# A change to a kernel

A Trainium2 kernel in raw Bass for eight cores. Each change is traced through the code before it is run; then its result is given, and at the end why.

## The inputs

From the reference program:

~~~python
kernel_name = 'mk_rec_standalone_d1_rec_r8_338394'
_drawn_inputs = setup_inputs
def setup_inputs(seed: int=0):
    np.random.seed(seed)
    _w = jnp.asarray
    def _rec_inputs():
        import jax
        import jax.numpy as jnp
        _rk = jax.random.key(seed)
        r_dense_features = -0.000520686 + 1.00062 * jax.random.normal(jax.random.fold_in(_rk, 1), (2048, 512), jnp.float32)
        r_sparse_features = jax.random.randint(jax.random.fold_in(_rk, 2), (26, 2048, 50), 0, 12500, jnp.int32)
        return (r_dense_features, r_sparse_features)
    r_dense_features, r_sparse_features = _rec_inputs()
    def _L0_rec_setup():
        import jax, jax.numpy as jnp
        import numpy as np
        NUM_TABLES = 26
        NUM_EMB = 12500
        EMB_DIM = 64
        DENSE_DIM = 512
        BATCH = 512
        BAG = 50
        HIDDEN_OUT = 512
        def _mlp(x, w1, b1, w2, b2):
            h = jax.nn.relu(x @ w1.T + b1)
            return jax.nn.relu(h @ w2.T + b2)
        key = jax.random.key(seed)
        ks = jax.random.split(key, 12)
        dense_features = jax.random.normal(ks[0], (BATCH, DENSE_DIM), dtype=jnp.float32)
        sparse_features = jax.random.randint(ks[1], (NUM_TABLES, BATCH, BAG), 0, NUM_EMB, dtype=jnp.int64)
        emb_tables = jax.random.normal(ks[2], (NUM_TABLES, NUM_EMB, EMB_DIM), dtype=jnp.float32) * 0.01
        d_w1 = jax.random.normal(ks[3], (DENSE_DIM, DENSE_DIM), dtype=jnp.float32) * (1.0 / np.sqrt(DENSE_DIM))
        d_b1 = jnp.zeros((DENSE_DIM,), dtype=jnp.float32)
        d_w2 = jax.random.normal(ks[4], (EMB_DIM, DENSE_DIM), dtype=jnp.float32) * (1.0 / np.sqrt(DENSE_DIM))
        d_b2 = jnp.zeros((EMB_DIM,), dtype=jnp.float32)
        feat_dim = EMB_DIM * NUM_TABLES + EMB_DIM
        o_w1 = jax.random.normal(ks[5], (HIDDEN_OUT, feat_dim), dtype=jnp.float32) * (1.0 / np.sqrt(feat_dim))
        o_b1 = jnp.zeros((HIDDEN_OUT,), dtype=jnp.float32)
        o_w2 = jax.random.normal(ks[6], (1, HIDDEN_OUT), dtype=jnp.float32) * (1.0 / np.sqrt(HIDDEN_OUT))
        o_b2 = jnp.zeros((1,), dtype=jnp.float32)
        return dict(dense_features=dense_features, sparse_features=sparse_features, emb_tables=emb_tables, d_w1=d_w1, d_b1=d_b1, d_w2=d_w2, d_b2=d_b2, o_w1=o_w1, o_b1=o_b1, o_w2=o_w2, o_b2=o_b2)
    _L0_rec_all = _L0_rec_setup()
    _L0_rec_in = {k: v for k, v in _L0_rec_all.items() if k in ('emb_tables', 'd_w1', 'd_b1', 'd_w2', 'd_b2', 'o_w1', 'o_b1', 'o_w2', 'o_b2')}
    del _L0_rec_all
    return {'r_dense_features': r_dense_features, 'r_sparse_features': r_sparse_features, 'L0_rec_emb_tables': _L0_rec_in['emb_tables'], 'L0_rec_d_w1': _L0_rec_in['d_w1'], 'L0_rec_d_b1': _L0_rec_in['d_b1'], 'L0_rec_d_w2': _L0_rec_in['d_w2'], 'L0_rec_d_b2': _L0_rec_in['d_b2'], 'L0_rec_o_w1': _L0_rec_in['o_w1'], 'L0_rec_o_b1': _L0_rec_in['o_b1'], 'L0_rec_o_w2': _L0_rec_in['o_w2'], 'L0_rec_o_b2': _L0_rec_in['o_b2']}
def setup_inputs(seed=0):
    import zlib
    import numpy as np
    out = dict(_drawn_inputs(seed))
    spreads = {'L0_rec_d_b1': (0.0, 0.1), 'L0_rec_d_b2': (0.0, 0.1), 'L0_rec_o_b1': (0.0, 0.1)}
    factors = {}
    for name, (base, spread) in spreads.items():
        noise = np.random.default_rng([zlib.crc32(name.encode()), seed]).standard_normal(out[name].shape)
        drawn = base * np.exp(spread * noise) if base else spread * noise
        out[name] = jnp.asarray(drawn.astype(out[name].dtype))
    for name, factor in factors.items():
        out[name] = (out[name] * factor).astype(out[name].dtype)
    return out
~~~

## The kernel

This version passes the check below.

~~~python
from contextlib import ExitStack
import numpy as np
import concourse.bass as bass
import concourse.mybir as mybir
P = 128
ALU = mybir.AluOpType
ACT = mybir.ActivationFunctionType
AXX = mybir.AxisListType.X
F32 = mybir.dt.float32
F32R = mybir.dt.float32r
BF16 = mybir.dt.bfloat16
U8 = mybir.dt.uint8
U16 = mybir.dt.uint16
I32 = mybir.dt.int32
CORES = 8
NT, NV, D = 26, 12500, 64
ROWS, BAG = 2048, 50
DI, HID = 512, 512
NB = ROWS // CORES
UNITS = NB // P
GATHERED = 3
NS = NT - GATHERED
LOW = -(-NV // P)
NVP = P * LOW
BL = 14
BLOCKS = LOW // BL
PLANES = 2
ROW_BLOCK = 7
ROW_BLOCKS = LOW // ROW_BLOCK
PAIRS = NB // 2
HALF = 64
IDX_ROWS = HALF + BAG
K1 = IDX_ROWS + 1
ONES = float(np.uint32(0x3F803F80).view(np.float32))
SHIFTS = float(np.uint32(0x4B004B00).view(np.float32))
PAD = 1 << 14
SECOND = 256.0
CP = 8
CC = 2 * CP
CHUNKS = PAIRS // CP
IDX_TABLES = 2
STRIDE = 128
SLOTS = 2
HALF_CHUNKS = 2
HPAIRS = HALF_CHUNKS * CP
ROUNDS = CHUNKS // HALF_CHUNKS
HIGHS = 4
LOWS = 3
PIECES = ((0, 2), (2, 4), (4, 7))
DENSE_PIECE = 2
RING = 3
LATE = 1
ACT_LEAD = 4
DVE_LEAD = 1
HIGH_LEAD = 1
DENSE_STEPS = (3, 4, 5, 6, 8)
GATHERS = GATHERED * UNITS
GROUP = 5
GROUPS = BAG // GROUP
GROUP_RING = 6
ADDS = GROUPS - 1
ADD_ROUNDS = 2
UNIT_STEPS = CHUNKS // 2
TURN_STEP = 2
W_RING = 2
assert LOW == BLOCKS * BL == ROW_BLOCKS * ROW_BLOCK and NB % P == 0 and 2 * D == P and BL == 2 * ROW_BLOCK \
    and LOW <= STRIDE and ROW_BLOCKS == CHUNKS - 2 and BAG % GROUP == 0 \
    and HIGHS == LOWS + HIGH_LEAD
GATHERS = GATHERED * UNITS
IDX_LOADS = -(-NS // IDX_TABLES)
COUNTED_STEPS = NS * CHUNKS
STEPS = COUNTED_STEPS + LATE + ROW_BLOCKS + 1
def place(k):
    return (k + ROW_BLOCKS) % CHUNKS
def block_due(n):
    t, b = divmod(n, BLOCKS)
    return CHUNKS * (t + 1) + LATE + BL // ROW_BLOCK * b
def unit_step(g):
    return UNIT_STEPS * (2 * (NS - 1) * (g + 1) // GATHERS)
def schedule():
    features = {}
    for t in range(NS - 1):
        features["counted", t] = CHUNKS * (t + 2)
    features["counted", NS - 1] = STEPS - 1
    for g in range(GATHERS):
        features["gathered", g] = unit_step(g) + TURN_STEP + 4
    return features, sorted(features, key=features.get)
def build():
    nc = bass.Bass("TRN2", target_bir_lowering=False)
    def dram(name, shape, dt=F32, kind="ExternalInput"):
        return nc.dram_tensor(name, shape, dt, kind=kind).ap()
    tables = dram("tables", [NT, NVP, D])
    pair_idx = dram("pair_idx", [IDX_LOADS, IDX_ROWS, IDX_TABLES, PAIRS], I32)
    bag_idx_in = dram("bag_idx", [P, GATHERS * BAG], I32)
    dense_t = dram("dense_t", [DI, NB])
    dw1_t = dram("dw1_t", [DI, DI])
    dw2_t = dram("dw2_t", [DI, D])
    db1 = dram("db1", [P, DI // P])
    db2 = dram("db2", [D, 1])
    ow1_first = dram("ow1_first", [D + 1, HID])
    ow1_counted = dram("ow1_counted", [NS, P, HID])
    ow1_gathered = dram("ow1_gathered", [GATHERED * D, HID])
    ow2_in = dram("ow2", [P, HID])
    ob2_in = dram("ob2", [P, 1])
    out = dram("out", [NB, 1], kind="ExternalOutput")
    with ExitStack() as ctx:
        def sb(name, shape, dt):
            return ctx.enter_context(nc.sbuf_tensor(name, shape, dt))
        def sem(name):
            return ctx.enter_context(nc.semaphore(name))
        raw = sb("raw", [P, BLOCKS, BL, D], F32)
        planes = sb("planes", [P, RING, BL, PLANES, D], F32)
        counts = sb("counts", [P, CHUNKS, ROW_BLOCK, CHUNKS, CC], F32)
        hot_high = sb("hot_high", [P, HIGHS, HPAIRS // 2, P, 2], BF16)
        hot_low = sb("hot_low", [P, LOWS, HPAIRS // 2, LOW, 2], BF16)
        idx = sb("idx", [P, IDX_TABLES, PAIRS], I32)
        high = sb("high", [P, 2, PAIRS], U16)
        low = sb("low", [P, 2, PAIRS], U16)
        iota = sb("iota", [P, P, 2], U16)
        ident = sb("ident", [P, P], F32)
        feat_t = sb("feat_t", [P, W_RING, NB], F32)
        w1 = sb("w1", [P, W_RING, HID], F32)
        w_ends = sb("w_ends", [P, HID], F32)
        bag_idx = sb("bag_idx_sb", [P, GATHERS * BAG], I32)
        rows_in = sb("rows_in", [P, GROUP_RING, GROUP * D], F32)
        bag_part = sb("bag_part", [P, GROUP * D], F32)
        base = rows_in[:, :, :].rearrange("p r d -> p (r d)")[:, 0:GATHERS * BAG].bitcast(I32)
        dense_out = sb("dense_out", [D + 1, NB], F32)
        b1 = sb("b1", [P, DI // P], F32)
        b2 = sb("b2", [D, 1], F32)
        ob2 = sb("ob2_sb", [P, 1], F32)
        y = sb("y", [P, UNITS], F32)
        slots = ctx.enter_context(nc.psum_tensor("slots", [P, SLOTS, CP * STRIDE], F32))
        hidden = [ctx.enter_context(nc.psum_tensor(f"hidden{k}", [P, 512], F32)) for k in range(UNITS)]
        acc = ctx.enter_context(nc.psum_tensor("acc", [P, 512], F32))
        turned = ctx.enter_context(nc.psum_tensor("turned", [P, 512], F32))
        consts_set = sem("consts_set")
        iota_ready = sem("iota_ready")
        ident_ready = sem("ident_ready")
        tails_set = sem("tails_set")
        idx_loaded = sem("idx_loaded")
        digits_set = sem("digits_set")
        piece_loaded = [sem(f"piece_loaded{i}") for i in range(len(PIECES))]
        block_rounded = sem("block_rounded")
        block_split = sem("block_split")
        hots_set = sem("hots_set")
        weighted_second = sem("weighted_second")
        slot_filled = sem("slot_filled")
        slot_emptied = sem("slot_emptied")
        rows_summed = sem("rows_summed")
        sums_copied = sem("sums_copied")
        gathered_summed = sem("gathered_summed")
        gathered_copied = sem("gathered_copied")
        bag_idx_loaded = sem("bag_idx_loaded")
        base_set = sem("base_set")
        rows_ready = sem("rows_ready")
        group_landed = [sem(f"group_landed{i}") for i in range(GROUP_RING)]
        group_added = sem("group_added")
        dense_loaded = sem("dense_loaded")
        dense_product = sem("dense_product")
        dense_done = sem("dense_done")
        ones_set = sem("ones_set")
        w_loaded = [sem(f"w_loaded{i}") for i in range(W_RING)]
        first_w_loaded = sem("first_w_loaded")
        last_w_loaded = sem("last_w_loaded")
        first_hidden_added = sem("first_hidden_added")
        hidden_added = sem("hidden_added")
        hidden_ready = sem("hidden_ready")
        final_step = sem("final_step")
        y_stored = sem("y_stored")
        dense_words = raw[:, PIECES[DENSE_PIECE][0]:PIECES[DENSE_PIECE][1], :, :].rearrange("p r l d -> p (r l d)")
        dw1 = dense_words[:, 0:4 * DI].rearrange("p (b o) -> p b o", b=4)
        dw2 = dense_words[:, 4 * DI:4 * DI + 4 * D].rearrange("p (b o) -> p b o", b=4)
        x_t = w1[:, :, :].rearrange("p a o -> p (a o)").rearrange("p (b n) -> p b n", b=4)
        dense_hid = [feat_t[:, 0, :], feat_t[:, 1, :], w_ends[:, 0:NB], w_ends[:, NB:2 * NB]]
        weighted = hot_high[:, :, :, :, :].rearrange("p a b c e -> p (a b c e)").bitcast(F32)[:, 0:UNITS * HID] \
            .rearrange("p (k o) -> p k o", k=UNITS)
        block = ctx.enter_context(nc.Block())
        BLOCKS_ALL = NS * BLOCKS
        features, order = schedule()
        place_of = {f: n for n, f in enumerate(order)}
        def stored(t, k):
            if t % 2 == 0:
                return counts[:, 0:ROW_BLOCKS, :, place(k), :]
            return counts[:, place(k), :, 0:ROW_BLOCKS, :].rearrange("p r a n -> p a r n")
        def counted_row(t, a, r):
            return counts[:, a, r, :, :] if t % 2 == 0 else counts[:, :, r, a, :]
        def feature_rows(f):
            return PLANES * D if f[0] == "counted" else D
        def hidden_step(f, k):
            if f[0] == "gathered":
                return features[f] if f[1] % UNITS == k else None
            return min(features[f] + k, STEPS - 1)
        gathered_bank = turned[0:D, 0:P]
        @block.sync
        def _(sp):
            def load_idx(i):
                if i >= 1:
                    sp.wait_ge(digits_set, 2 * IDX_TABLES * i)
                sp.dma_start(idx[0:IDX_ROWS, :, :], pair_idx[i]).then_inc(idx_loaded, 16)
            def load_piece(t, j):
                first, end = PIECES[j]
                if t >= 1:
                    sp.wait_ge(block_split, BLOCKS * (t - 1) + end)
                elif j == DENSE_PIECE:
                    sp.wait_ge(dense_product, 5)
                sp.dma_start(raw[:, first:end, :, :],
                             tables[t].rearrange("(p l) d -> p l d", l=LOW)[:, first * BL:end * BL, :]) \
                  .then_inc(piece_loaded[j], 16)
            def load_weights(n):
                if n >= W_RING:
                    sp.wait_ge(hidden_added, n - W_RING + 1)
                kind, i = order[n]
                rows = feature_rows(order[n])
                src = ow1_counted[i] if kind == "counted" else ow1_gathered[D * (i // UNITS):D * (i // UNITS + 1), :]
                sp.dma_start(w1[0:rows, n % W_RING, :], src).then_inc(w_loaded[n % W_RING], 16)
            def freed(t, j):
                return block_due(BLOCKS * (t - 1) + PIECES[j][1] - 1) - DVE_LEAD
            load_idx(0)
            sp.wait_ge(dense_loaded, 16 * 5)
            weights = 0
            for t in range(NS):
                for j in range(len(PIECES)):
                    while weights < len(order) and t >= 1 and \
                            (weights < W_RING or features[order[weights - W_RING]] + 2 < freed(t, j)):
                        load_weights(weights)
                        weights += 1
                    load_piece(t, j)
                    if (t, j) == (0, DENSE_PIECE):
                        sp.dma_start(w_ends[0:D + 1, :], ow1_first).then_inc(first_w_loaded, 16)
                        sp.dma_start(ob2[:, :], ob2_in).then_inc(last_w_loaded, 16)
                if t % IDX_TABLES == 0 and t // IDX_TABLES + 1 < IDX_LOADS:
                    load_idx(t // IDX_TABLES + 1)
                if t == 1:
                    sp.wait_ge(first_hidden_added, 1)
                    sp.dma_start(w_ends[:, :], ow2_in).then_inc(last_w_loaded, 16)
            for n in range(weights, len(order)):
                load_weights(n)
            sp.wait_ge(final_step, 2 * UNITS + 1)
            sp.dma_start(out.rearrange("(k p) a -> p (k a)", p=P), y[:, :], allow_slow_non_contiguous=True) \
              .then_inc(y_stored, 16)
            sp.wait_ge(y_stored, 16)
        @block.gpsimd
        def _(pool):
            pool.iota(iota[:, :, :], pattern=[[1, P], [0, 2]], base=0, channel_multiplier=0).then_inc(iota_ready, 1)
            pool.dma_start(bag_idx[:, :], bag_idx_in).then_inc(bag_idx_loaded, 16)
            pool.wait_ge(iota_ready, 1)
            tails = hot_high[96:P, :, :, :, :].rearrange("p a b c e -> p a (b c e)").bitcast(F32)
            for i in range(HIGHS):
                pool.memset(tails[:, i, :], ONES).then_inc(tails_set, 1)
                pool.wait_ge(tails_set, i + 1)
            pool.memset(dense_out[D:D + 1, :], 1.0).then_inc(ones_set, 1)
            pool.wait_ge(ones_set, 1)
            pool.memset(ident[:, :], 0.0).then_inc(consts_set, 1)
            pool.wait_ge(consts_set, 1)
            pool.affine_select(out=ident[:, :], in_=ident[:, :], compare_op=ALU.not_equal, fill=1.0,
                               base=0, pattern=[[-1, P]], channel_multiplier=1).then_inc(ident_ready, 1)
            pool.wait_ge(ident_ready, 1)
            pool.iota(base.rearrange("p (t n) -> p t n", t=GATHERED), pattern=[[NVP, GATHERED], [0, UNITS * BAG]],
                      base=NS * NVP, channel_multiplier=0).then_inc(base_set, 1)
            pool.wait_ge(base_set, 1)
            pool.wait_ge(bag_idx_loaded, 16)
            pool.tensor_tensor(bag_idx[:, :], bag_idx[:, :], base, ALU.add).then_inc(rows_ready, 1)
            pool.wait_ge(rows_ready, 1)
            all_rows = tables.rearrange("t v d -> (t v) d")
            for m in range(GATHERS * GROUPS):
                if m >= GROUP_RING:
                    g, k = divmod(m - GROUP_RING, GROUPS)
                    pool.wait_ge(group_added, ADDS * g + max(k, 1))
                for n in range(m * GROUP, (m + 1) * GROUP):
                    j = n % GROUP
                    pool.indirect_dma_start(rows_in[:, m % GROUP_RING, j * D:(j + 1) * D], None, all_rows,
                                            bass.IndirectOffsetOnAxis(ap=bag_idx[:, n:n + 1], axis=0)) \
                        .then_inc(group_landed[m % GROUP_RING], 16)
            for i in range(GROUP_RING):
                pool.wait_ge(group_landed[i], 16 * GROUP * len(range(i, GATHERS * GROUPS, GROUP_RING)))
        @block.tensor
        def _(pe):
            def count_chunk(step):
                r = step // HALF_CHUNKS
                if step % HALF_CHUNKS == 0:
                    pe.wait_ge(weighted_second, r + 1)
                if step >= SLOTS:
                    pe.wait_ge(slot_emptied, step - SLOTS + 1)
                for i in range(CP):
                    pair = CP * (step % HALF_CHUNKS) + i
                    last = pe.matmul(slots[:, step % SLOTS, i * STRIDE:i * STRIDE + LOW],
                                     hot_high[0:K1, r % HIGHS, pair // 2, :, pair % 2],
                                     hot_low[0:K1, r % LOWS, pair // 2, :, pair % 2], start=True, stop=True)
                last.then_inc(slot_filled, 1)
            def sum_rows(t, a):
                if a == 0 and t == NS - 1:
                    pe.wait_ge(slot_emptied, CHUNKS * (t + 1))
                if a == 0 and t >= 1:
                    pe.wait_ge(sums_copied, t)
                n = BLOCKS * t + a * ROW_BLOCK // BL
                if a * ROW_BLOCK % BL == 0:
                    pe.wait_ge(block_split, n + 1)
                for r in range(ROW_BLOCK):
                    row = a * ROW_BLOCK + r
                    mm = pe.matmul(acc[:, 0:NB], planes[:, n % RING, row % BL, :, :].rearrange("p s d -> p (s d)").bitcast(F32R),
                                   counted_row(t, a, r).bitcast(F32R), start=(row == 0), stop=(row == LOW - 1))
                mm.then_inc(rows_summed, 1)
            def dense_product_of(o):
                if o == 0:
                    pe.wait_ge(dense_loaded, 16 * 5)
                if o >= 2:
                    pe.wait_ge(dense_done, o - 1 if o < 4 else 4)
                for b in range(4):
                    if o < 4:
                        last = pe.matmul(hidden[o % 2][:, 0:NB], dw1[:, b, o * P:(o + 1) * P], x_t[:, b, :],
                                         start=(b == 0), stop=(b == 3))
                    else:
                        last = pe.matmul(hidden[0][0:D, 0:NB], dw2[:, b, :], dense_hid[b], start=(b == 0), stop=(b == 3))
                last.then_inc(dense_product, 1)
            def turn_gathered(g):
                if g == 0:
                    pe.wait_ge(ident_ready, 1)
                pe.wait_ge(group_added, ADDS * (g + 1))
                if g > 0:
                    pe.wait_ge(gathered_copied, g)
                for j in range(GROUP):
                    mm = pe.matmul(gathered_bank, bag_part[:, j * D:(j + 1) * D], ident[:, :],
                                   start=(j == 0), stop=(j == GROUP - 1))
                mm.then_inc(gathered_summed, 1)
            def add_hidden(f, k):
                n = place_of[f]
                rows = feature_rows(f)
                cols = slice(k * P, (k + 1) * P) if f[0] == "counted" else slice(0, P)
                if k == 0 or f[0] == "gathered":
                    pe.wait_ge(w_loaded[n % W_RING], 16 * (n // W_RING + 1))
                    if f[0] == "counted":
                        pe.wait_ge(sums_copied, f[1] + 1)
                    else:
                        pe.wait_ge(gathered_copied, f[1] + 1)
                mm = pe.matmul(hidden[k][:, :], feat_t[0:rows, n % W_RING, cols], w1[0:rows, n % W_RING, :],
                               start=False, stop=(n == len(order) - 1))
                if n == len(order) - 1:
                    mm.then_inc(hidden_ready, 1)
                elif k == UNITS - 1 or f[0] == "gathered":
                    mm.then_inc(hidden_added, 1)
            def first_hidden():
                pe.wait_ge(first_w_loaded, 16)
                pe.wait_ge(ones_set, 1)
                pe.wait_ge(dense_done, 5)
                for k in range(UNITS):
                    mm = pe.matmul(hidden[k][:, :], dense_out[:, k * P:(k + 1) * P], w_ends[0:D + 1, :], start=True, stop=False)
                mm.then_inc(first_hidden_added, 1)
            for step in range(STEPS):
                if step < COUNTED_STEPS:
                    count_chunk(step)
                if step in DENSE_STEPS:
                    dense_product_of(DENSE_STEPS.index(step))
                if step == DENSE_STEPS[4] + ROUNDS:
                    first_hidden()
                t, a = divmod(step - LATE, CHUNKS)
                if t >= 1 and a < ROW_BLOCKS:
                    sum_rows(t - 1, a)
                for g in range(GATHERS):
                    if step == unit_step(g) + TURN_STEP:
                        turn_gathered(g)
                for f in order:
                    for k in range(UNITS):
                        if hidden_step(f, k) == step:
                            add_hidden(f, k)
        @block.scalar
        def _(act):
            act.dma_start(x_t[:, :, :], dense_t.rearrange("(b p) n -> p b n", p=P)).then_inc(dense_loaded, 16)
            act.dma_start(dw1[:, :, :], dw1_t.rearrange("(b p) o -> p b o", p=P)).then_inc(dense_loaded, 16)
            act.dma_start(dw2[:, :, :], dw2_t.rearrange("(b p) o -> p b o", p=P)).then_inc(dense_loaded, 16)
            act.dma_start(b1[:, :], db1).then_inc(dense_loaded, 16)
            act.dma_start(b2[:, :], db2).then_inc(dense_loaded, 16)
            act.wait_ge(iota_ready, 1)
            act.activation(y[:, 0:1], iota[:, 0:1, 0], ACT.Copy)
            def dense_layer(o):
                act.wait_ge(dense_product, o + 1)
                if o < 4:
                    dst, src, bias = dense_hid[o], hidden[o % 2][:, 0:NB], b1[:, o:o + 1]
                else:
                    dst, src, bias = dense_out[0:D, :], hidden[0][0:D, 0:NB], b2[:, 0:1]
                act.activation(dst, src, ACT.Relu, bias=bias).then_inc(dense_done, 1)
            def round_block(n):
                t, b = divmod(n, BLOCKS)
                for j, (first, end) in enumerate(PIECES):
                    if b == first:
                        act.wait_ge(piece_loaded[j], 16 * (t + 1))
                if n >= RING:
                    act.wait_ge(rows_summed, BL // ROW_BLOCK * (n - RING + 1))
                act.activation(planes[:, n % RING, :, 0, :].bitcast(F32R), raw[:, n % BLOCKS, :, :], ACT.Copy) \
                    .then_inc(block_rounded, 1)
            def features_free(f):
                if place_of[f] >= W_RING:
                    act.wait_ge(hidden_added, place_of[f] - W_RING + 1)
            def copy_sums(t):
                act.wait_ge(rows_summed, ROW_BLOCKS * (t + 1))
                features_free(("counted", t))
                act.activation(feat_t[:, place_of["counted", t] % W_RING, :], acc[:, 0:NB], ACT.Copy) \
                    .then_inc(sums_copied, 1)
            def copy_gathered(g):
                act.wait_ge(gathered_summed, g + 1)
                features_free(("gathered", g))
                act.activation(feat_t[0:D, place_of["gathered", g] % W_RING, 0:P], gathered_bank, ACT.Copy) \
                    .then_inc(gathered_copied, 1)
            def take_counts(step):
                t, k = divmod(step, CHUNKS)
                assert place(k) >= ROW_BLOCKS or LATE + place(k) < k
                act.wait_ge(slot_filled, step + 1)
                src = slots[:, step % SLOTS, :].bitcast(U8).rearrange("p (i l s) -> p l i s", i=CP, s=4)[:, 0:LOW, :, 0:2] \
                    .rearrange("p (a r) i s -> p a r i s", r=ROW_BLOCK)
                act.activation(stored(t, k).bitcast(F32R).rearrange("p a r (i s) -> p a r i s", s=2), src, ACT.Copy) \
                    .then_inc(slot_emptied, 1)
            blocks = 0
            for i in range(COUNTED_STEPS):
                while blocks < BLOCKS_ALL and block_due(blocks) <= i + ACT_LEAD:
                    round_block(blocks)
                    blocks += 1
                take_counts(i)
                if i - 1 in DENSE_STEPS:
                    dense_layer(DENSE_STEPS.index(i - 1))
                if i % CHUNKS == LATE + ROW_BLOCKS and i >= CHUNKS:
                    copy_sums(i // CHUNKS - 1)
                for g in range(GATHERS):
                    if i == unit_step(g) + TURN_STEP + 2:
                        copy_gathered(g)
            for n in range(blocks, BLOCKS_ALL):
                round_block(n)
            copy_sums(NS - 1)
        @block.vector
        def _(dve):
            rows = slice(0, IDX_ROWS)
            def split_high(t):
                dve.wait_ge(idx_loaded, 16 * (t // IDX_TABLES + 1))
                dve.tensor_scalar(high[rows, t % 2, :], idx[rows, t % IDX_TABLES, :], 1.0 / LOW, -(LOW - 1) / (2 * LOW),
                                  ALU.mult, ALU.add).then_inc(digits_set, 1)
            def split_low(t):
                dve.wait_ge(digits_set, 2 * t + 1)
                dve.scalar_tensor_tensor(low[rows, t % 2, :], high[rows, t % 2, :], -float(LOW), idx[rows, t % IDX_TABLES, :],
                                         ALU.mult, ALU.add).then_inc(digits_set, 1)
            def compare(dst, size, digit, r):
                t, h = divmod(r, ROUNDS)
                shape = [IDX_ROWS, HPAIRS // 2, size, 2]
                a = iota[rows, 0:size, :].unsqueeze(1).to_broadcast(shape)
                b = digit[rows, t % 2, h * HPAIRS:(h + 1) * HPAIRS].rearrange("p (b e) -> p b e", e=2) \
                    .unsqueeze(2).to_broadcast(shape)
                return dve.tensor_tensor(dst, a, b, ALU.is_equal)
            def high_one_hots(r):
                if r % ROUNDS == 0:
                    dve.wait_ge(digits_set, 2 * (r // ROUNDS) + 1)
                compare(hot_high[rows, r % HIGHS, :, :, :], P, high, r).then_inc(hots_set, 1)
            def low_one_hots(r):
                if r % ROUNDS == 0:
                    dve.wait_ge(digits_set, 2 * (r // ROUNDS) + 2)
                compare(hot_low[rows, r % LOWS, :, :, :], LOW, low, r).then_inc(hots_set, 1)
            def weight_second(r, highs):
                second = hot_low[HALF:IDX_ROWS, r % LOWS, :, :, :].rearrange("p b l e -> p (b l e)")
                dve.wait_ge(hots_set, highs + r + 1)
                dve.tensor_scalar(second, second, SECOND, None, ALU.mult).then_inc(weighted_second, 1)
            def take_rest(n):
                dve.wait_ge(block_rounded, n + 1)
                dve.tensor_tensor(planes[:, n % RING, :, 1, :].bitcast(F32R), raw[:, n % BLOCKS, :, :], planes[:, n % RING, :, 0, :], ALU.subtract) \
                    .then_inc(block_split, 1)
            def add_group(g, k):
                m = GROUPS * g + k
                if k == 1:
                    dve.wait_ge(group_landed[(m - 1) % GROUP_RING], 16 * GROUP * ((m - 1) // GROUP_RING + 1))
                    if g > 0:
                        dve.wait_ge(gathered_summed, g)
                else:
                    dve.wait_ge(group_added, ADDS * g + k - 1)
                dve.wait_ge(group_landed[m % GROUP_RING], 16 * GROUP * (m // GROUP_RING + 1))
                before = rows_in[:, (m - 1) % GROUP_RING, :] if k == 1 else bag_part[:, :]
                dve.tensor_tensor(bag_part[:, :], before, rows_in[:, m % GROUP_RING, :], ALU.add).then_inc(group_added, 1)
            dve.memset(hot_low[96:P, :, :, :, :].rearrange("p a b l e -> p (a b l e)").bitcast(F32), SHIFTS)
            split_high(0)
            split_low(0)
            dve.wait_ge(iota_ready, 1)
            highs, blocks = 0, 0
            for r in range(NS * ROUNDS):
                t, i = divmod(r, ROUNDS)
                if i == 3 and t + 1 < NS:
                    split_high(t + 1)
                if r >= LOWS:
                    dve.wait_ge(slot_filled, HALF_CHUNKS * (r - LOWS + 1))
                while highs < NS * ROUNDS and highs <= r + min(r, HIGH_LEAD):
                    if highs < HIGHS:
                        dve.wait_ge(tails_set, highs + 1)
                    high_one_hots(highs)
                    highs += 1
                low_one_hots(r)
                if i == 3 and t + 1 < NS:
                    split_low(t + 1)
                while blocks < BLOCKS_ALL and block_due(blocks) <= HALF_CHUNKS * r + DVE_LEAD:
                    take_rest(blocks)
                    blocks += 1
                weight_second(r, highs)
                for g in range(GATHERS):
                    last = unit_step(g) // HALF_CHUNKS
                    for k in range(1, GROUPS):
                        if r == last - ADD_ROUNDS * (GROUPS - 1 - k):
                            add_group(g, k)
            for n in range(blocks, BLOCKS_ALL):
                take_rest(n)
            dve.wait_ge(last_w_loaded, 16 * 2)
            for k in range(UNITS):
                n = 2 * k
                dve.wait_ge(hidden_ready, k + 1)
                dve.scalar_tensor_tensor(weighted[:, k, :], hidden[k][:, :], 0.0, w_ends[:, :], ALU.max, ALU.mult) \
                    .then_inc(final_step, 1)
                dve.wait_ge(final_step, n + 1)
                dve.tensor_reduce(y[:, k:k + 1], weighted[:, k, :], AXX, ALU.add).then_inc(final_step, 1)
            dve.wait_ge(final_step, 2 * UNITS)
            dve.tensor_scalar(y[:, :], y[:, :], ob2[:, 0:1], 0.0, ALU.add, ALU.max).then_inc(final_step, 1)
    return nc
def kernel(r_dense_features, r_sparse_features, L0_rec_emb_tables, L0_rec_d_w1, L0_rec_d_b1, L0_rec_d_w2, L0_rec_d_b2,
           L0_rec_o_w1, L0_rec_o_b1, L0_rec_o_w2, L0_rec_o_b2):
    from concourse.bass_utils import run_bass_kernel_spmd
    def lay(a):
        return np.ascontiguousarray(np.asarray(a))
    dense, sparse = np.asarray(r_dense_features), np.asarray(r_sparse_features)
    tables = np.zeros((NT, NVP, D), np.float32)
    tables[:, :NV] = np.asarray(L0_rec_emb_tables)
    ow1_t = np.asarray(L0_rec_o_w1).T
    shared = {
        "tables": tables,
        "dw1_t": lay(np.asarray(L0_rec_d_w1).T),
        "dw2_t": lay(np.asarray(L0_rec_d_w2).T),
        "db1": lay(np.asarray(L0_rec_d_b1).reshape(DI // P, P).T),
        "db2": lay(np.asarray(L0_rec_d_b2).reshape(D, 1)),
        "ow1_first": lay(np.concatenate([ow1_t[:D], np.asarray(L0_rec_o_b1).reshape(1, HID)])),
        "ow1_counted": lay(np.concatenate([ow1_t[D:D + NS * D].reshape(NS, D, HID)] * PLANES, axis=1)),
        "ow1_gathered": lay(ow1_t[D + NS * D:]),
        "ow2": lay(np.repeat(np.asarray(L0_rec_o_w2).reshape(1, HID), P, axis=0)),
        "ob2": lay(np.repeat(np.asarray(L0_rec_o_b2).reshape(1, 1), P, axis=0)),
    }
    maps = []
    for c in range(CORES):
        mine = sparse[:, c * NB:(c + 1) * NB, :]
        order = np.concatenate([np.arange(CP * place(k), CP * (place(k) + 1)) for k in range(CHUNKS)])
        bags = mine[:NS].reshape(NS, PAIRS, 2, BAG)[:, order].transpose(2, 0, 3, 1)
        pair_idx = np.full((IDX_LOADS * IDX_TABLES, IDX_ROWS, PAIRS), PAD, np.int32)
        pair_idx[0:NS, 0:BAG] = bags[0]
        pair_idx[0:NS, HALF:IDX_ROWS] = bags[1]
        pair_idx = lay(pair_idx.reshape(IDX_LOADS, IDX_TABLES, IDX_ROWS, PAIRS).transpose(0, 2, 1, 3))
        bag_idx = mine[NS:].reshape(GATHERED, UNITS, P, BAG).transpose(2, 0, 1, 3).reshape(P, GATHERS * BAG)
        maps.append({**shared, "pair_idx": pair_idx, "bag_idx": lay(bag_idx),
                     "dense_t": lay(dense[c * NB:(c + 1) * NB].T)})
    res = run_bass_kernel_spmd(build(), maps, core_ids=list(range(CORES)))
    return np.concatenate([res.results[c]["out"] for c in range(CORES)], axis=0)
~~~

## The check

Each version is built for the chip and then run in the instruction-level simulator with its race detector on. The run must end, and the outputs must be finite and agree with the reference within bounds. A version can fail by a data race, a semaphore race, a deadlock, NaN or inf, wrong values, a read of memory that it has not written, or a refusal by the build. The simulator fills memory that was never written with NaN and refuses most reads of bytes that still belong to an earlier tile. The race detector takes semaphore waits and drains, with what follows from them, as order. Queue order serves between TensorE's matmuls and transposes, except in the row-tile case below; on another engine it does not order a compute instruction's write after an earlier compute instruction's read, whatever the distance. It also counts as data races, when nothing orders them, two engines on one PSUM bank and 32-partition quadrant, reads included; two matmuls from different row tiles of one tiling mode into one bank and quadrant; and two Pool instructions in which different Q7 cores both read or both write the same 16 partitions, the cores being counted from each operand's start partition. A wait on an engine's compute instruction covers its earlier compute instructions. Most reads of SBUF or PSUM bytes last written under another tensor's name are refused, padding included.

## Change 1, to the kernel above

~~~diff
--- before.py
+++ after.py
@@ -47,17 +47,18 @@
 HIGHS = 4
 LOWS = 3
 PIECES = ((0, 2), (2, 4), (4, 7))
-DENSE_PIECE = 2
 RING = 3
 LATE = 1
 ACT_LEAD = 4
 DVE_LEAD = 1
 HIGH_LEAD = 1
-DENSE_STEPS = (3, 4, 5, 6, 8)
+DENSE_FIRST = 4
+DENSE_LAST = DENSE_FIRST + 17
+FIRST_HIDDEN = DENSE_LAST + 6
 GATHERS = GATHERED * UNITS
 GROUP = 5
 GROUPS = BAG // GROUP
-GROUP_RING = 6
+GROUP_RING = 7
 ADDS = GROUPS - 1
 ADD_ROUNDS = 2
 UNIT_STEPS = CHUNKS // 2
@@ -76,7 +77,7 @@
     t, b = divmod(n, BLOCKS)
     return CHUNKS * (t + 1) + LATE + BL // ROW_BLOCK * b
 def unit_step(g):
-    return UNIT_STEPS * (2 * (NS - 1) * (g + 1) // GATHERS)
+    return CHUNKS + UNIT_STEPS * (2 * (NS - 2) * (g + 1) // GATHERS)
 def schedule():
     features = {}
     for t in range(NS - 1):
@@ -124,7 +125,7 @@
         bag_idx = sb("bag_idx_sb", [P, GATHERS * BAG], I32)
         rows_in = sb("rows_in", [P, GROUP_RING, GROUP * D], F32)
         bag_part = sb("bag_part", [P, GROUP * D], F32)
-        base = rows_in[:, :, :].rearrange("p r d -> p (r d)")[:, 0:GATHERS * BAG].bitcast(I32)
+        base = bag_part[:, 0:GATHERS * BAG].bitcast(I32)
         dense_out = sb("dense_out", [D + 1, NB], F32)
         b1 = sb("b1", [P, DI // P], F32)
         b2 = sb("b2", [D, 1], F32)
@@ -168,11 +169,10 @@
         hidden_ready = sem("hidden_ready")
         final_step = sem("final_step")
         y_stored = sem("y_stored")
-        dense_words = raw[:, PIECES[DENSE_PIECE][0]:PIECES[DENSE_PIECE][1], :, :].rearrange("p r l d -> p (r l d)")
-        dw1 = dense_words[:, 0:4 * DI].rearrange("p (b o) -> p b o", b=4)
-        dw2 = dense_words[:, 4 * DI:4 * DI + 4 * D].rearrange("p (b o) -> p b o", b=4)
         x_t = w1[:, :, :].rearrange("p a o -> p (a o)").rearrange("p (b n) -> p b n", b=4)
-        dense_hid = [feat_t[:, 0, :], feat_t[:, 1, :], w_ends[:, 0:NB], w_ends[:, NB:2 * NB]]
+        dw1 = rows_in[:, :, :].rearrange("p r d -> p (r d)")[:, 0:4 * DI].rearrange("p (b o) -> p b o", b=4)
+        dw2 = w_ends[:, 0:4 * D].rearrange("p (b o) -> p b o", b=4)
+        dense_hid = [feat_t[:, 0, :], feat_t[:, 1, :], w_ends[:, 4 * D:4 * D + NB], bag_part[:, 0:NB]]
         weighted = hot_high[:, :, :, :, :].rearrange("p a b c e -> p (a b c e)").bitcast(F32)[:, 0:UNITS * HID] \
             .rearrange("p (k o) -> p k o", k=UNITS)
         block = ctx.enter_context(nc.Block())
@@ -202,14 +202,14 @@
                 first, end = PIECES[j]
                 if t >= 1:
                     sp.wait_ge(block_split, BLOCKS * (t - 1) + end)
-                elif j == DENSE_PIECE:
-                    sp.wait_ge(dense_product, 5)
                 sp.dma_start(raw[:, first:end, :, :],
                              tables[t].rearrange("(p l) d -> p l d", l=LOW)[:, first * BL:end * BL, :]) \
                   .then_inc(piece_loaded[j], 16)
             def load_weights(n):
                 if n >= W_RING:
                     sp.wait_ge(hidden_added, n - W_RING + 1)
+                else:
+                    sp.wait_ge(dense_product, 4)
                 kind, i = order[n]
                 rows = feature_rows(order[n])
                 src = ow1_counted[i] if kind == "counted" else ow1_gathered[D * (i // UNITS):D * (i // UNITS + 1), :]
@@ -226,7 +226,8 @@
                         load_weights(weights)
                         weights += 1
                     load_piece(t, j)
-                    if (t, j) == (0, DENSE_PIECE):
+                    if (t, j) == (1, 0):
+                        sp.wait_ge(dense_product, 5)
                         sp.dma_start(w_ends[0:D + 1, :], ow1_first).then_inc(first_w_loaded, 16)
                         sp.dma_start(ob2[:, :], ob2_in).then_inc(last_w_loaded, 16)
                 if t % IDX_TABLES == 0 and t // IDX_TABLES + 1 < IDX_LOADS:
@@ -263,6 +264,7 @@
             pool.tensor_tensor(bag_idx[:, :], bag_idx[:, :], base, ALU.add).then_inc(rows_ready, 1)
             pool.wait_ge(rows_ready, 1)
             all_rows = tables.rearrange("t v d -> (t v) d")
+            pool.wait_ge(dense_product, 4)
             for m in range(GATHERS * GROUPS):
                 if m >= GROUP_RING:
                     g, k = divmod(m - GROUP_RING, GROUPS)
@@ -301,18 +303,18 @@
                     mm = pe.matmul(acc[:, 0:NB], planes[:, n % RING, row % BL, :, :].rearrange("p s d -> p (s d)").bitcast(F32R),
                                    counted_row(t, a, r).bitcast(F32R), start=(row == 0), stop=(row == LOW - 1))
                 mm.then_inc(rows_summed, 1)
-            def dense_product_of(o):
-                if o == 0:
+            def dense_product_of(o, b):
+                if o == 0 and b == 0:
                     pe.wait_ge(dense_loaded, 16 * 5)
-                if o >= 2:
+                if o >= 2 and b == 0:
                     pe.wait_ge(dense_done, o - 1 if o < 4 else 4)
-                for b in range(4):
-                    if o < 4:
-                        last = pe.matmul(hidden[o % 2][:, 0:NB], dw1[:, b, o * P:(o + 1) * P], x_t[:, b, :],
-                                         start=(b == 0), stop=(b == 3))
-                    else:
-                        last = pe.matmul(hidden[0][0:D, 0:NB], dw2[:, b, :], dense_hid[b], start=(b == 0), stop=(b == 3))
-                last.then_inc(dense_product, 1)
+                if o < 4:
+                    mm = pe.matmul(hidden[o % 2][:, 0:NB], dw1[:, b, o * P:(o + 1) * P], x_t[:, b, :],
+                                   start=(b == 0), stop=(b == 3))
+                else:
+                    mm = pe.matmul(hidden[0][0:D, 0:NB], dw2[:, b, :], dense_hid[b], start=(b == 0), stop=(b == 3))
+                if b == 3:
+                    mm.then_inc(dense_product, 1)
             def turn_gathered(g):
                 if g == 0:
                     pe.wait_ge(ident_ready, 1)
@@ -349,9 +351,11 @@
             for step in range(STEPS):
                 if step < COUNTED_STEPS:
                     count_chunk(step)
-                if step in DENSE_STEPS:
-                    dense_product_of(DENSE_STEPS.index(step))
-                if step == DENSE_STEPS[4] + ROUNDS:
+                if DENSE_FIRST <= step < DENSE_FIRST + 16:
+                    dense_product_of(*divmod(step - DENSE_FIRST, 4))
+                if DENSE_LAST <= step < DENSE_LAST + 4:
+                    dense_product_of(4, step - DENSE_LAST)
+                if step == FIRST_HIDDEN:
                     first_hidden()
                 t, a = divmod(step - LATE, CHUNKS)
                 if t >= 1 and a < ROW_BLOCKS:
@@ -415,8 +419,9 @@
                     round_block(blocks)
                     blocks += 1
                 take_counts(i)
-                if i - 1 in DENSE_STEPS:
-                    dense_layer(DENSE_STEPS.index(i - 1))
+                for o in range(5):
+                    if i == (DENSE_FIRST + 4 * o if o < 4 else DENSE_LAST) + 4:
+                        dense_layer(o)
                 if i % CHUNKS == LATE + ROW_BLOCKS and i >= CHUNKS:
                     copy_sums(i // CHUNKS - 1)
                 for g in range(GATHERS):
~~~

### Trace

1. Hunks in order.
 - Constants: `DENSE_STEPS` becomes `DENSE_FIRST = 4`, `DENSE_LAST = 21`, `FIRST_HIDDEN = 27`; `GROUP_RING` goes from 6 to 7.
 - `unit_step` shifts the first five of the six gathered units.
 - `base` moves from `rows_in` to `bag_part`.
 - `dw1` moves from `raw` to `rows_in`, `dw2` to `w_ends[:, 0:256]`, `dense_hid[2]` to `w_ends[:, 256:512]`, `dense_hid[3]` to `bag_part[:, 0:256]`.
 - SP: the last piece of table 0 loses its `dense_product` 5 wait; the first two weight loads wait for `dense_product` 4; `ow1_first` is loaded at (1, 0) after `dense_product` 5.
 - Pool: waits for `dense_product` 4 before the gathers.
 - PE: dense products run one matmul per step, `first_hidden` at step 27.
 - ACT: `dense_layer(o)` at i = 8, 12, 16, 20, 25.

2. Space. Bytes per partition: raw 25088, planes 21504, counts 114688, hot_high 16384, hot_low 9408, idx 1024, high, low, iota and ident 2048 together, feat_t 2048, w1 4096, w_ends 2048, bag_idx 1200, rows_in 7·320·4 = 8960, bag_part 1280, dense_out 1024, b1, b2, ob2 and y 32. The sum is 210832. The Trainium skill's SBUF page gives about 208 KiB usable. It fits with about 2,000 to spare, enough for rounding the small tensors up.

3. View sizes. `dw1` takes 2048 of the 2240 words of `rows_in`. `base` takes 300 of 320 words of `bag_part`. `dw2` ends at word 256 and `dense_hid[2]` begins there. All are in range, and fp32 matmul operands keep their type.

4. Who writes `rows_in` while `dw1` lives there? ACT's DMA fills it, and PE waits `dense_loaded` 80 at step 4. PE reads it in o = 0..3, steps 4 to 19. The gathers come after `pool.wait_ge(dense_product, 4)`, and that increment is on the last matmul of o = 3. `base` no longer touches `rows_in`. This pair is ordered.

5. `w_ends`. ACT writes `dense_hid[2]` at i = 16. PE reads `dw2` and `dense_hid[2]` in steps 21 to 24. SP's `ow1_first` load follows `sp.wait_ge(dense_product, 5)`. The later `ow2_in` load waits `first_hidden_added`, which covers the reads of `first_hidden`.

6. `w1` and `x_t`. The loads n = 0 and n = 1 both take the else branch, `sp.wait_ge(dense_product, 4)`, after the last `x_t` read. `feat_t[:, 0:2]` holds `dense_hid[0..1]`, read by PE at steps 21 and 22; the first `copy_sums(0)` comes at i = 31, after `slot_filled` 32, which PE raises at step 31. That orders the overwrite.

7. Can SP stall? At (1, 0) it waits `dense_product` 4 (PE step 19), `block_split` 2, then `dense_product` 5 (PE step 24). PE to step 24 needs one-hots of tables 0 and 1, whose indices are in `pair_idx[0]`. `load_idx(1)` is issued already at the end of t = 0, behind `digits_set` 4. DVE's `split_low(1)` comes at r = 3. `take_rest(1)` is due at 19, so it runs at r = 9. None needs SP's later work. PE step 21 waits `dense_done` 4, made at ACT i = 20 after `slot_filled` 21, already raised by step 20. Step 27 waits `dense_done` 5, made at i = 25. No cycle appears.

8. PSUM. o = 2 overwrites `hidden[0]` at step 12 after `dense_done` 1 (i = 8). o = 3 at step 16 waits `dense_done` 2 (i = 12). o = 4 waits 4. Interleaved `slots` matmuls lie in other banks, so their `start` does not clear these groups' bits.

9. Gather schedule. `unit_step` is 72, 128, 184, 240, 296, 352; gathered features fall at 78, 134, and so on to 358, between counted ones at multiples of 16 and 383. `add_group(0, 1)` runs at r = 36 − 16 = 20, the last at r = 36. `turn_gathered(0)` is at step 74. For m = 7 Pool waits `group_added` 1, for m = 8 also 1, for m = 9 it waits 2; slot 0 is read by k = 1, slot 1 by k = 1, slot 2 by k = 2. Each reuse is covered. The final waits use `GROUP_RING` consistently.

10. `bag_part` now has three users: Pool's `base`, ACT's `dense_hid[3]`, and DVE's group sums. DVE against PE first: DVE at r = 20 waits `slot_filled` 36, past PE step 24, so the product's read is done before the sums are written.

11. ACT against Pool on `bag_part`. Pool writes `pool.iota(base...)`, columns 0..299 on all partitions, incrementing `base_set`, then reads it in `pool.tensor_tensor(bag_idx[:, :], bag_idx[:, :], base, ALU.add).then_inc(rows_ready, 1)`. ACT writes columns 0..255 in `dense_layer(3)` at i = 20. Does any wait lead from `rows_ready` or `base_set` to that ACT instruction?
 - `base_set` and `rows_ready` are waited on only by Pool.
 - ACT's own waits on Pool: `iota_ready` 1, the very first Pool instruction. `dense_product` 4 and `slot_filled` 21 come from PE.
 - PE by step 20 waits on `weighted_second`, `slot_emptied`, `dense_loaded`, `dense_done`, and `block_split` for the row sums from step 17. Its Pool waits, `ones_set` (step 27) and `ident_ready` (step 74), come later, and both precede `base` in Pool's program anyway.
 - DVE waits `iota_ready` and `tails_set` up to 4; those memsets precede the `base` iota. `group_landed` is first waited on at r = 20, step 40.
 - SP waits on no Pool semaphore.
 So nothing orders the Pool write and read of `base` before ACT's write. Pool's new wait for `dense_product` 4 stands after the `tensor_tensor`, so it does not order it the other way either. In the old code `base` lay in `rows_in`, which ACT never touched.

12. Would timing hide it? Pool likely finishes early, so values may be right, but the detector takes order from waits, and the ISA has no queue order across engines. The overlap in columns 0..255 is real.

13. Weighing: spaces, PSUM, SP's new waits and the gather ring close. The pair ACT `dense_layer(3)` write against Pool `base` iota and add on `bag_part` has no chain on any schedule. The forecast is a data race in SBUF, reported at about ACT step 20 of table 1.

Verdict before the run: it fails with a data race (chance of passing: 6 in 100).

### Result

The version failed with a data race.

~~~text
RaceCondition: Single-core race (core 0)
WRITE(bag_part) without proper synchronization with prior op READ(bag_part) which is Pool instruction #15, but this WRITE is only synchronized with Pool instructions through #10.
Prior Instruction I-295 :  PL TensorTensor out=[dt.int32@bag_idx_sb_set:[[300, 128], [1, 300]]] in=[dt.int32@bag_idx_sb_set:[[300, 128], [1, 300]], dt.int32@bag_part_set:[[320, 128], [1, 300]]] op=AluOpType.add  update:S[rows_ready]++1
Current Instruction I-7138 : ACT Activation out=[dt.float32@bag_part_set:[[320, 128], [1, 256]]] in=[dt.float32@hidden1_set:[[512, 128], [1, 256]], dt.float32@b1_set+3:[[4, 128], [1, 1]], 1, 0] func=ActivationFunctionType.Relu  update:S[dense_done]++1
~~~

## Trying a fix

Step 11 found this fault. READ(bag_part) by Pool #15 is the `tensor_tensor` on `base`; the WRITE is `dense_layer(3)`, reading `hidden1` and `b1_set+3`. Its Pool knowledge ends at #10. A wait for `rows_ready` 1 before that write supplies the order and keeps the new placement.

~~~diff
--- before.py
+++ after.py
@@ -379,4 +379,6 @@
             def dense_layer(o):
                 act.wait_ge(dense_product, o + 1)
+                if o == 3:
+                    act.wait_ge(rows_ready, 1)
                 if o < 4:
                     dst, src, bias = dense_hid[o], hidden[o % 2][:, 0:NB], b1[:, o:o + 1]
~~~

`rows_ready` rises when the Pool add completes, after its wait on `base_set`, so the ACT write follows both the iota and the read. The add needs only Pool's earlier work and its index DMA, while `dense_product` is awaited later, so no cycle forms. `rows_ready` has one increment and no space changes. The group sums already follow that add and the last PE read. A hidden second fault in the moved buffers is the remaining risk, a small one. Chance of passing: 90 in 100.

The patched version passed the check.

The pass confirms that the wait closes the reported race, and that no second fault stood behind it under the check; the patched version was not run on a chip. The patch cures the fault. The wait stands in `dense_layer(3)` alone and keeps every placement of the change. It gives up ACT's freedom to write `bag_part` before Pool's add has ended.

## Why change 1 failed

The rule that decides the case is that engines are ordered only by semaphores. It is in the Trainium skill's architecture overview, which calls unsynchronised access to one memory a real hazard. In the kernel before change 1 `base` lay in `rows_in`, which ACT never wrote, and `dense_hid[3]` lay in `w_ends`. On a chip a late Pool would add float bits to the row indices or overwrite the hidden activations.

The trace in hindsight. The forecast was right, and by the reported pair. Step 11 decided it: it listed the Pool semaphores that ACT, PE, DVE and SP wait on, and none covers the add before `dense_layer(3)`. Recounted: the SBUF sum is 210832 bytes; `unit_step` gives 72 to 352; `add_group(0, 1)` falls at r = 20, behind `slot_filled` 36; `copy_sums(0)` falls at i = 31. The patched version changes none of these, so its pass settles under the check the doubts about space, the SP waits, the PSUM groups and the gather ring. Step 12's "Pool likely finishes early" is a guess on timing.

To carry over. When two scratch views are moved onto overlapping bytes of one buffer, pair each engine that touches one view with every other engine that touches the other, where either writes, and find a chain of semaphore waits and drains leading from the first user's last accesses, reads and writes alike, to the second user's first access. A semaphore that only its own engine waits on gives no such order to a second user on another engine, unless a later increment from that engine is waited on, directly or through others, before the second user's access.
